# A change to a kernel

A Trainium2 kernel in raw Bass. Each change is traced through the code before it is run; then its result is given, and at the end why.

## The inputs

From the reference program:

~~~python
kernel_name = 'mk_gnn_resnorm_d4_gnn_r32_5c7e2c'
~~~

The reference program's inputs, by name, type and shape:

~~~text
x: float32 [3125, 96]
src: int32 [103125]
dst: int32 [103125]
edge_attr_96: float32 [103125, 96]
edge_weight: float32 [103125]
L0_gnn_weight: float32 [96, 96]
L0_gnn_bias: float32 [96]
L1_gnn_W1: float32 [96, 96]
L1_gnn_b1: float32 [96]
L1_gnn_W2: float32 [96, 96]
L1_gnn_b2: float32 [96]
L1_gnn_W3: float32 [96, 96]
L1_gnn_b3: float32 [96]
L2_gnn_W1: float32 [96, 96]
L2_gnn_b1: float32 [96]
L2_gnn_W2: float32 [96, 96]
L2_gnn_b2: float32 [96]
L2_gnn_gn1_w: float32 [96]
L2_gnn_gn1_b: float32 [96]
L2_gnn_gn1_a: float32 [96]
L2_gnn_gn2_w: float32 [96]
L2_gnn_gn2_b: float32 [96]
L2_gnn_gn2_a: float32 [96]
L3_gnn_Wq: float32 [96, 96]
L3_gnn_bq: float32 [96]
L3_gnn_Wk: float32 [96, 96]
L3_gnn_bk: float32 [96]
L3_gnn_We: float32 [96, 96]
L3_gnn_be: float32 [96]
L3_gnn_Wv: float32 [96, 96]
L3_gnn_bv: float32 [96]
~~~

## The kernel

This version passes the check below. Parts that the changes do not touch are left out, as marked.

~~~python
from contextlib import ExitStack
import numpy as np
import concourse.bass as bass
from concourse import mybir
F32 = mybir.dt.float32
BF16 = mybir.dt.bfloat16
I32 = mybir.dt.int32
ALU = mybir.AluOpType
ACT = mybir.ActivationFunctionType
AX = mybir.AxisListType
P = 128
HALF_P = P // 2
N = 3125
D = 96
E = 103125
HEADS = 8
HD = D // HEADS
NT = -(-N // P)
NPAD = NT * P
LAST = N - (NT - 1) * P
COLS = 3136
BANK = 512
# ... lines 23 to 25 left out
PB = 5
G = 8
NG = -(-E // (P * G))
ET = NG * G
# ... lines 30 to 33 left out
WINDOW = 8
REACH = 20
# ... lines 36 to 41 stand in the diff
Q4 = 4
# ... lines 43 to 45 left out
NQ = ET // Q4
SLOTS = 8
ROUNDS = NQ // SLOTS
ROWW = D + HEADS
# ... lines 50 to 56 left out
class Phase:
    def __init__(self, nc, stack, name):
        self.nc, self.stack, self.name, self.sems = nc, stack, name, []
# ... lines 60 to 63 left out
    def sb(self, name, shape, dt=F32):
        return self.stack.enter_context(self.nc.sbuf_tensor(f"{self.name}_{name}", shape, dt))
    def ps(self, name, shape):
        return self.stack.enter_context(self.nc.psum_tensor(f"{self.name}_{name}", shape, F32))
    def sem(self, name):
        self.sems.append(self.nc.alloc_semaphore(f"{self.name}_{name}"))
        return self.sems[-1]
# ... lines 71 to 86 left out
def reaches(step, n):
    return not isinstance(step, int) or step >= n
# ... lines 89 to 93 left out
        mem = Phase(nc, ctx, "build_adjacency")
# ... lines 95 to 106 left out
        before = mem.sb("before", [P, P], BF16)
# ... lines 108 to 138 left out
            def load(g, s):
                keys = key_dram[bass.ds(g * (G * P), G * P)].partition_broadcast(P)
                sp.dma_start(keyrow[:, s, :], keys).then_inc(row_landed[s], 16)
# ... lines 142 to 297 left out
def first_pass(nc, x_nm, adj, adj_count, adj_weight, x, agg):
    ctx = ExitStack()
    with ctx:
        mem = Phase(nc, ctx, "first_pass")
# ... lines 302 to 325 left out
            def load(t, s):
                sp.dma_start(pair[:, s], rows[bass.ds(t, 1)].squeeze(0)).then_inc(pair_landed[s], 16)
# ... lines 328 to 346 left out
            def split(t, s, use, first=False):
                act.wait_ge(pair_landed[s], 16 * (use + 1))
                if not first:
                    act.wait_ge(stored[s], 32 * use)
                    act.wait_ge(tiles_done, t - 1)
                nc.scalar.activation(count[:, s, :], pair[:, s, :, 0], ACT.Copy).then_inc(counts_ready, 1)
                act.wait_ge(odeg_ready, t + 1)
                nc.scalar.activation(osd[s][:], odeg[s][:], ACT.Sqrt).then_inc(osd_ready, 1)
# ... lines 355 to 380 left out
        def _(dve):
# ... lines 382 to 407 left out
            scale(NT - 1, 0, NT // 2)
# ... lines 409 to 415 stand in the diff
        counts = mem.sb("counts", [P, NT, P], BF16)
        hot_lo = [mem.sb(f"hot_lo{s}", [P, 4, G, P], BF16) for s in range(2)]
# ... lines 418 to 431 left out
        ps_four = [mem.ps(f"ps_four{s}", [P, 2, BANK]) for s in range(2)]
# ... lines 433 to 439 left out
        rest_ready = mem.sem("rest_ready")
        piece_ready = mem.sem("piece_ready")
# ... lines 442 to 447 stand in the diff
        multiplied = mem.sem("multiplied")
        added = mem.sem("added")
        block_done = mem.sem("block_done")
        converted = mem.sem("converted")
        last_converted = mem.sem("last_converted")
        weights_stored = [mem.sem(f"weights_stored{q}") for q in range(SLOTS_B)]
        counts_stored = mem.sem("counts_stored")
        heads_clear = mem.sem("heads_clear")
        tails_clear = mem.sem("tails_clear")
        overlap_clear = mem.sem("overlap_clear")
        folded = mem.sem("folded")
        odeg_ps = mem.sem("odeg_ps")
        odeg_ready = mem.sem("odeg_ready")
# ... lines 461 to 469 stand in the diff
                body(r, range(4))
# ... lines 471 to 473 left out
            body(LAST_ROUND, range(NG - (4 * LAST_ROUND - 2)))
        def slot(q):
# ... lines 476 to 482 stand in the diff
        def _(sp):
# ... lines 484 to 495 stand in the diff
            sp.wait_ge(x_loaded, 16)
            sp.wait_ge(last_converted, 5)
            sp.dma_start(c_blocks[NT - 1], last_counts.rearrange("p t c -> p (t c)")).then_inc(last_stored, 16)
        @block.gpsimd
        def _(pool):
            nc.gpsimd.iota(iota_i[:], pattern=[[1, PLACES]], base=0, channel_multiplier=0).then_inc(iota_ready, 1)
# ... lines 502 to 523 stand in the diff
            act.wait_ge(iota_ready, 1)
            nc.scalar.activation(lane_of[:], iota_i[:, 0:LANES + 1], ACT.Copy).then_inc(rows_ready, 1)
            act.wait_ge(rest_ready, 1)
            nc.scalar.activation(piece[:], parts[:, 2, :], ACT.Copy).then_inc(piece_ready, 1)
            nc.scalar.activation(tile_of[:], iota_i[:, 0:NT + 1], ACT.Copy).then_inc(rows_ready, 1)
            nc.scalar.activation(place_of[:], iota_i[:], ACT.Copy).then_inc(rows_ready, 1)
            act.wait_ge(hi_f_ready, 1)
            nc.scalar.activation(hi[:], hi_f[:], ACT.Copy).then_inc(hi_ready, 1)
            act.wait_ge(piece_ready, 1)
# ... lines 533 to 550 stand in the diff
                            done = nc.scalar.activation(hot_lo[s][:, 1 + part, j, :], hot_lo[s][:, 0, j, :], ACT.Copy,
# ... lines 552 to 564 stand in the diff
        def _(pe):
            pe.wait_ge(noughts_ready, 2)
            for k in range(54):
                nc.tensor.matmul(ps_four[k % 2][:, 0, 0:NT * REACH], nought[:], noughts[:], start=True, stop=True)
            def spots(g):
                why = "the first node of the place of a tile in the reach of its four, cut off at its end"
                _, at = nc.values_load_multi_w_load_instructions(in_reach[0:1, bass.ds(G * g, G)], engines=(mybir.EngineType.PE,), min_val=0,
                                                                 max_val=REACH - WINDOW, skip_runtime_bounds_check_because=why)
                return at
            def body(r, batches):
                for k in batches:
                    g, s = 4 * r - 2 + k, k % 2
                    at = spots(g)
                    for u in range(2):
                        q = 2 * g + u
# ... lines 580 to 585 stand in the diff
                        for m in range(Q4):
# ... lines 587 to 592 stand in the diff
                                                    start=isinstance(g, int) and g == 0 and e == 0, stop=is_last(g) and e == G - 1)
                            if is_last(g) and e == G - 1:
                                last.then_inc(odeg_ps, 1)
                            for part in range(3):
                                last = nc.tensor.matmul(cells[:, 1], hot_lo[s][:, 1 + part, e, :], hot[s][:, e, :],
                                                        start=False, stop=m == Q4 - 1 and part == 2)
                        last.then_inc(multiplied, 1)
            rounds(pe, body, 1)
        @block.vector
        def _(dve):
# ... lines 603 to 614 left out
            def pairs(a, n):
                return a.rearrange("p g (a two) -> p g a two", two=2)
# ... lines 617 to 624 left out
            def places(g, s, half):
                n, m = PLACES // 2, G // 2
                table = place2[:, bass.ds(g * G + half * m, m), :].unsqueeze(2).broadcast_to((P, m, n, 2))
# ... lines 628 to 632 left out
            def third(g, s):
                n = P // 2
                dve.wait_ge(lo_ready, g + 1)
                nc.vector.tensor_tensor(pairs(hot_lo[s][:, 3, :, :], n), pairs(hot_lo[s][:, 0, :, :], n), same(third2, g, n), ALU.mult)
# ... lines 637 to 669 stand in the diff
                    more = not is_last(g)
                    at = ats[2 * (k - batches[0]):]
                    closes = k == 0 and reaches(r, 2)
                    folds = closes and r % SLOTS_B == 2
# ... lines 674 to 714 left out
            nc.vector.tensor_scalar(ci[:], ps_odeg[:, 0:NT], 1.0, None, ALU.max).then_inc(odeg_ready, 1)
            dve.wait_ge(added, NQ)
            fold(LAST_ROUND + 1)
            dve.wait_ge(folded, (LAST_ROUND - 1) // SLOTS_B + 1)
# ... lines 719 to 729 stand in the diff
    W_SLOTS, C_SLOTS = 4, 4
    CHUNKS = NT // PB
    D3 = 3 * D
# ... lines 733 to 741 stand in the diff
        z = mem.sb("z", [P, D])
        aggT = [mem.sb(f"aggT{s}", [D + 1, LANES]) for s in range(2)]
# ... lines 744 to 767 left out
        wrow = mem.sb("wrow", [NT, NT, LANES])
        wsum = mem.sb("wsum", [NT, LANES])
# ... lines 770 to 774 left out
        deg = [mem.ps(f"deg{s}", [P, BANK]) for s in range(2)]
        ps_out = [deg[0], deg[1], acc[1], prod[1]]
        loaded = mem.sem("loaded")
        first_loaded = mem.sem("first_loaded")
# ... lines 779 to 785 stand in the diff
        g_ready = mem.sem("g_ready")
        column_ready = mem.sem("column_ready")
        no_in_ready = mem.sem("no_in_ready")
        wsum_ready = mem.sem("wsum_ready")
# ... lines 790 to 829 left out
# ... lines 830 to 839 stand in the diff
# ... lines 840 to 846 left out
        def chunk(c):
            return slice(PB * c, PB * (c + 1))
# ... lines 849 to 851 left out
        def _(sp):
            def load(j):
                if count_job(j):
                    n, s = c_index(j), c_index(j) % C_SLOTS
                    if n >= C_SLOTS:
                        before = n - C_SLOTS if n - C_SLOTS < NT else n - C_SLOTS + 3 * NT
                        sp.wait_ge(acc_done, before + 1)
                    sp.dma_start(c_tab[s][:].rearrange("p t c -> p (t c)"), c_blocks[j % NT]).then_inc(c_landed[s], 16)
                else:
                    n, s = w_index(j), w_index(j) % W_SLOTS
# ... lines 862 to 889 stand in the diff
            sp.dma_start(q3_dram[N:N + P, :], none_b[:]).then_inc(tables_stored, 16)
            for c in range(CHUNKS):
# ... lines 892 to 900 left out
                sp.dma_start(q3_dram[area, :].rearrange("(t p) c -> p t c", p=L), g3[0:L, chunk(c), 0:D3]).then_inc(tables_stored, 16)
            sp.wait_ge(tables_stored, 16 * (2 + 2 * CHUNKS))
        @block.gpsimd
# ... lines 904 to 913 stand in the diff
            nc.gpsimd.memset(none[:], 0.0).then_inc(none_ready, 1)
            nc.gpsimd.memset(none_b[:], 0.0).then_inc(none_ready, 1)
            for c in range(CHUNKS - 1):
# ... lines 917 to 928 left out
                nc.gpsimd.tensor_tensor(g3[0:L, chunk(c), 2 * D:D3], left, g3[0:L, chunk(c), D:2 * D], ALU.subtract).then_inc(q3_ready, 1)
        @block.scalar
        def _(act):
            def split(n, source):
                nc.scalar.copy(g3[0:L, chunk(n % CHUNKS), 0:D], source).then_inc(piece_ready, 1)
            def split_on(n):
                act.wait_ge(rest_ready, n + 1)
# ... lines 936 to 942 stand in the diff
                nc.scalar.activation(cj[0:L, b:b + 1], cj[0:L, b:b + 1], ACT.Sqrt).then_inc(cj_sqrt, 1)
                act.wait_ge(no_in_ready, b + 1)
                nc.scalar.activation(no_msg[b % 2][0:L], x[0:L, b, :], ACT.Copy, scale=no_in[0:L, b:b + 1]).then_inc(no_msg_ready, 1)
# ... lines 946 to 963 left out
            for k in range(PASSES):
                for b in range(NT):
# ... lines 966 to 974 left out
                    if k == 0:
                        if b > 0:
                            deviation(b - 1)
                        if b == W_DEG_AT:
# ... lines 979 to 985 stand in the diff
                            for late in range(b - 2, NT):
                                first_g(late)
# ... lines 988 to 1026 left out
        def _(pe):
# ... lines 1028 to 1082 left out
            for j in range(JOBS):
# ... lines 1084 to 1089 left out
                for t in range(NT):
                    last = main(j, t)
# ... lines 1092 to 1098 stand in the diff
                    if j >= 1 and not (b == 0 and k == 5):
# ... lines 1100 to 1147 left out
        def _(dve):
            def column(a, b):
                return a[0:L, b:b + 1]
            def spread(a, c):
                return a[0:L, chunk(c)].unsqueeze(2).broadcast_to((L, PB, D))
            def split(n, source):
                dve.wait_ge(piece_ready, 2 * n + 1)
                nc.vector.tensor_tensor(rest[n % 2][0:L], source, g3[0:L, chunk(n % CHUNKS), 0:D], ALU.subtract).then_inc(rest_ready, 1)
            def split_on(n):
                dve.wait_ge(piece_ready, 2 * n + 2)
                nc.vector.tensor_tensor(g3[0:L, chunk(n % CHUNKS), 2 * D:D3], rest[n % 2][0:L], g3[0:L, chunk(n % CHUNKS), D:2 * D],
                                        ALU.subtract).then_inc(g3_ready, 1)
# ... lines 1160 to 1166 stand in the diff
                nc.vector.memset(aggT[s][D:D + 1, :], 1.0)
            dve.drain()
            dve.sem_inc(consts_ready, 1)
            split_on(CHUNKS - 1)
            def sums(j):
# ... lines 1172 to 1176 left out
                if j < NT:
# ... lines 1178 to 1185 left out
                    nc.vector.scalar_tensor_tensor(h[j % 2][0:L], z[0:L], column(cj, b), no_msg[j % 2][0:L], ALU.mult, ALU.add).then_inc(h_ready, 1)
                else:
# ... lines 1188 to 1193 stand in the diff
                nc.vector.bn_stats(st[0:L], a[0:L])
                dve.drain()
# ... lines 1196 to 1201 stand in the diff
                nc.vector.tensor_scalar(x[0:L, b, :], a[0:L], mv[0:L, 0:1], sd[0:L], ALU.subtract, ALU.mult).then_inc(x_ready, 1)
            def finish(j):
# ... lines 1204 to 1222 left out
                nc.vector.tensor_tensor(z[0:L], x[0:L, b, :], g3[0:L, b, 0:D], ALU.subtract)
                dve.drain()
# ... lines 1225 to 1234 stand in the diff
                nc.vector.memset(pos[:], 1.0)
                dve.drain()
                nc.vector.tensor_scalar(pos[0:L], dis[0:L], 0.0, None, ALU.is_gt)
                nc.vector.tensor_scalar(dis[0:L], dis[0:L], 1e-30, None, ALU.max)
                dve.drain()
                dve.sem_inc(dis_max, 1)
# ... lines 1241 to 1312 left out
            for j in range(1, NT):
# ... lines 1314 to 1321 stand in the diff
            for j in range(NT, 4 * NT):
                finish(j)
                dve.drain()
            for i in range(2):
                first = (4 + i) * NT
# ... lines 1327 to 1363 left out
        mem = Phase(nc, ctx, "first_layer_out")
# ... lines 1365 to 1369 left out
        loop = mem.sb("loop", [P, NT, P])
# ... lines 1371 to 1475 left out
        mem = Phase(nc, ctx, "convolutions")
        table = mem.sb("table", [P, SLOTS, COLS])
# ... lines 1478 to 1527 left out
            def load(k, i, j):
                tile = tables[k].rearrange("(t p) c -> t p c", p=P)[bass.ds(SLOTS * i + j, 1)].squeeze(0)
                sp.dma_start(table[:, j, 0:N], tile[:, 0:N]).then_inc(table_landed[j], 16)
# ... lines 1531 to 1710 left out
def examine_edges(nc, src_i, dst_i, dst_cols, src_cols, dst_flat, w_cols, dstf_dram, key, dst_f, rel, minus_node, first_node,
                  in_reach, is_sorted, parts, hi_f, ring_col, strip, ident, eps):
    ctx = ExitStack()
    with ctx:
        mem = Phase(nc, ctx, "examine_edges")
# ... lines 1716 to 1723 left out
        steps = mem.sb("steps", [P, NQ])
# ... lines 1725 to 1728 left out
        middle = mem.sb("middle", [P, 1])
# ... lines 1730 to 1741 stand in the diff
        w_loaded = mem.sem("w_loaded")
# ... lines 1743 to 1758 left out
        outside_ready = mem.sem("outside_ready")
# ... lines 1760 to 1771 left out
        def _(pool):
            nc.gpsimd.memset(zero[:], 0.0).then_inc(zero_ready, 1)
            nc.gpsimd.memset(middle[:], 0.5 - LANES).then_inc(middle_ready, 1)
            nc.gpsimd.iota(lane_i[:], pattern=[[1, 1]], base=0, channel_multiplier=1).then_inc(lane_ready, 1)
            nc.gpsimd.iota(block_i[:], pattern=[[LANES, NT + 2], [0, 2 * ROUND]], base=-LANES, channel_multiplier=0).then_inc(block_ready, 1)
            nc.gpsimd.memset(ident[:], 0.0)
            pool.drain()
            nc.gpsimd.affine_select(out=ident[:], in_=ident[:], compare_op=ALU.not_equal, fill=1.0, base=0,
# ... lines 1780 to 1787 stand in the diff
            act.wait_ge(dst_loaded, 16)
            nc.scalar.activation(first_node[:], dst_i[0:1, :].rearrange("p (q k) -> p q k", k=Q4)[:, :, 0], ACT.Copy)
            act.wait_ge(src_loaded, 16)
            nc.scalar.activation(key[:], src_i[:], ACT.Copy).then_inc(src_ready, 1)
# ... lines 1792 to 1795 left out
            nc.scalar.activation(fdst[:], fdst_i[:], ACT.Copy).then_inc(flat_ready, 1)
# ... lines 1797 to 1806 stand in the diff
            nc.scalar.activation(parts[:, 0, :], parts[:, 3, :].bitcast(BF16)[:, 0:ET], ACT.Copy)
        @block.tensor
        def _(pe):
# ... lines 1810 to 1812 left out
            pe.wait_ge(outside_ready, 2)
            nc.tensor.matmul(ps_out[:], ones[:, 0:1], outside[:], start=True, stop=True).then_inc(out_ps, 1)
        @block.vector
        def _(dve):
            def by_four(row):
                return row.rearrange("p (q k) -> p q k", k=Q4)
# ... lines 1819 to 1825 stand in the diff
# ... lines 1826 to 1846 left out
            nc.vector.scalar_tensor_tensor(ring_col[:], turn[:], -float(RING), by_four(dst_f[0:1])[:, :, 0], ALU.mult, ALU.add)
            dve.wait_ge(off_block_ready, 1)
            nc.vector.tensor_reduce(most[:, 0:1], off_block[:], AX.X, ALU.max)
# ... lines 1850 to 1867 stand in the diff
            nc.vector.reduce_sum(verdict[:], ps_out[:], axis=AX.X)
            dve.drain()
            nc.vector.tensor_scalar(is_sorted[:], verdict[:], 0.5, None, ALU.is_lt)
# ... lines 1871 to 1874 left out
        mem = Phase(nc, ctx, "attention_tables")
# ... lines 1876 to 1939 left out
        mem = Phase(nc, ctx, "attention_windowed")
# ... lines 1941 to 1992 left out
        L = LANES
# ... lines 1994 to 2001 left out
            def load(i, s):
                q = SLOTS * i + s
                if reaches(q, SLOTS):
                    sp.wait_ge(far_ready, q - SLOTS + 1)
                    sp.wait_ge(eq_ready, q - SLOTS + 1)
                sp.dma_start(attr[0:D, s, :], attr_T[:, bass.ds(q * (Q4 * P), Q4 * P)]).then_inc(edges_landed[s], 16)
                sp.dma_start(drow[:, s, :], dstf_dram[bass.ds(q * (Q4 * P), Q4 * P)].partition_broadcast(Q_LANES)).then_inc(edges_landed[s], 16)
                at = sp.value_load(first_node[0:1, bass.ds(q, 1)], min_val=0, max_val=N)
                sp.dma_start(q_rows[:, s, :], q3_rows[bass.ds(at * QPARTS, Q_LANES), :]).then_inc(edges_landed[s], 16)
# ... lines 2011 to 2245 left out
        mem = Phase(nc, ctx, "attention_general")
# ... lines 2247 to 2250 left out
        before = mem.sb("abefore", [P, P])
# ... lines 2252 to 2257 left out
        earlier = mem.sb("aearlier", [P, Q4])
# ... lines 2259 to 2294 left out
            def load(q, s, first=False):
                if not first:
                    sp.wait_ge(prep_ready, q - 1)
                    sp.wait_ge(e_ready, q - 1)
                sp.dma_start(attr[0:D, s, :], attr_T[:, bass.ds(q * (Q4 * P), Q4 * P)]).then_inc(edges_landed[s], 16)
                sp.dma_start(drow[:, s, :], dstf_dram[bass.ds(q * (Q4 * P), Q4 * P)].partition_broadcast(P)).then_inc(edges_landed[s], 16)
# ... lines 2301 to 2466 left out
        mem = Phase(nc, ctx, "attention_out")
# ... lines 2468 to 2501 left out
def build(nc, a):
    def dram(name, shape):
        return nc.dram_tensor(name, shape, F32).ap()
# ... lines 2505 to 2513 left out
    w_blocks = dram("w_blocks", [NT, P, NT * LANES])
    c_blocks = nc.dram_tensor("c_blocks", [NT, P, NT * P], BF16).ap()
    columns = [a[f"L2_gnn_{k}"] for k in ("b1", "gn1_w", "gn1_b", "gn1_a", "b2", "gn2_w", "gn2_b", "gn2_a")]
    with (
        nc.sbuf_tensor("ident", [P, P], F32) as ident,
        nc.sbuf_tensor("eps", [P, 2], F32) as eps,
        nc.sbuf_tensor("src_i", [P, ET], I32) as src_i,
        nc.sbuf_tensor("dst_i", [P, ET], I32) as dst_i,
        nc.sbuf_tensor("rel", [P, ET], F32) as rel,
        nc.sbuf_tensor("minus_node", [P, NQ], F32) as minus_node,
        nc.sbuf_tensor("first_node", [1, NQ], I32) as first_node,
        nc.sbuf_tensor("in_reach", [1, ET], I32) as in_reach,
        nc.sbuf_tensor("is_sorted", [1, 1], I32) as is_sorted,
        nc.sbuf_tensor("key", [P, ET], F32) as key,
# ... lines 2528 to 2554 stand in the diff
            build_adjacency(nc, key, dst_i, a["w_cols"], a["src_flat"], a["dst_flat"], key_dram, dstf_dram, adj)
            with nc.sbuf_tensor("w_deg", [P, NT], F32) as w_deg:
                with nc.sbuf_tensor("agg", [P, NPAD], F32) as agg:
# ... lines 2558 to 2563 left out
                with nc.sbuf_tensor("total_all", [P, NT, ROWW], F32) as total:
# ... lines 2565 to 2594 left out
    for name, value in given.items():
# ... lines 2596 to 2599 left out
    for name, value in arrays.items():
# ... lines 2601 to 2605 left out
~~~

## The check

Each version is built for the chip and then run in the instruction-level simulator with its race detector on. The run must end, and the outputs must be finite and agree with the reference within bounds. A version can fail by a data race, a semaphore race, a deadlock, NaN or inf, wrong values, a read of memory that it has not written, or a refusal by the build. The simulator fills memory that was never written with NaN and refuses most reads of bytes that still belong to an earlier tile. The race detector takes semaphore waits and drains, with what follows from them, as order. Queue order serves between TensorE's matmuls and transposes, except in the row-tile case below; on another engine it does not order a compute instruction's write after an earlier compute instruction's read, whatever the distance. It also counts as data races, when nothing orders them, two engines on one PSUM bank and 32-partition quadrant, reads included; two matmuls from different row tiles of one tiling mode into one bank and quadrant; and two Pool instructions in which different Q7 cores both read or both write the same 16 partitions, the cores being counted from each operand's start partition. A wait on an engine's compute instruction covers its earlier compute instructions. Most reads of SBUF or PSUM bytes last written under another tensor's name are refused, padding included.

## Change 1, to the kernel above

~~~diff
--- before.py
+++ after.py
@@ -36,6 +36,7 @@
 PLACES = NT * WINDOW
 LANES = N // NT
 SLOTS_B = 4
+FIRST_TABLES = 4
 RING = SLOTS_B * LANES
 ROUND = 16
 HALF_ROUND = ROUND // 2
@@ -409,7 +410,7 @@
             dve.wait_ge(tiles_done, NT)
             nc.vector.tensor_copy(agg[0:D + 2, HALF:N], acc[0:D + 2, HALF:N])
 def add_edges(nc, key, dst_f, ring_col, in_reach, parts, hi_f, strip, x_lanes, ident, ci, x, w_blocks, c_blocks, last_stored,
-              first_table, first_landed):
+              first_tables, first_landed, count_ring):
     ctx = ExitStack()
     with ctx:
         mem = Phase(nc, ctx, "add_edges")
@@ -442,6 +443,11 @@
         middle_ready = mem.sem("middle_ready")
         noughts_ready = mem.sem("noughts_ready")
         strip_clear = mem.sem("strip_clear")
+        ring_clear = mem.sem("ring_clear")
+        middle_done = mem.sem("middle_done")
+        copied = mem.sem("copied")
+        count_folded = mem.sem("count_folded")
+        ring_free = mem.sem("ring_free")
         lo_ready = mem.sem("lo_ready")
         hot_ready = mem.sem("hot_ready")
         parts_ready = mem.sem("parts_ready")
@@ -461,9 +467,8 @@
         osd_ready = mem.sem("osd_ready")
         block = ctx.enter_context(nc.Block())
         LAST_ROUND = NT
-        last_counts = hot_lo[1][:].rearrange("p v g c -> p (v g c)")[:, 0:NT * P].rearrange("p (t c) -> p t c", c=P)
-        BY_ACT = G // 2
-        CONVERT_AT = (5, 7, 8, 10, 11)
+        last_counts = hot_lo[0][:].rearrange("p v g c -> p (v g c)")[:, 0:NT * P].rearrange("p (t c) -> p t c", c=P)
+        BY_ACT = 3
         def rounds(eng, body, apart):
             body(0, range(2, 4))
             for r in range(1, apart):
@@ -476,7 +481,7 @@
             return slice((q % SLOTS_B) * LANES, (q % SLOTS_B + 1) * LANES)
         def last_part(n):
             some = slice(n * NT // 5, (n + 1) * NT // 5)
-            return last_counts[:, some, 0:LANES], strip[:, 0, some, slot(NT - 1)]
+            return last_counts[:, some, 0:LANES], count_ring[:, some, slot(NT - 1)]
         def is_last(g):
             return isinstance(g, int) and g == NG - 1
         @block.sync
@@ -484,12 +489,13 @@
             sp.dma_start(x[0:LANES], x_lanes).then_inc(x_loaded, 16)
             for b in range(NT - 1):
                 sp.wait_ge(block_done, b + 1)
-                sp.dma_start(w_blocks[b].rearrange("p (t c) -> p t c", c=LANES), strip[:, 1, :, slot(b)]).then_inc(weights_stored[b % SLOTS_B], 16)
+                sp.dma_start(w_blocks[b].rearrange("p (t c) -> p t c", c=LANES), strip[:, :, slot(b)]).then_inc(weights_stored[b % SLOTS_B], 16)
                 sp.wait_ge(converted, b + 1)
                 sp.dma_start(c_blocks[b], counts[:].rearrange("p t c -> p (t c)")).then_inc(counts_stored, 16)
-                if b == NT - 3:
-                    sp.wait_ge(counts_stored, 16)
-                    sp.dma_start(first_table[:].rearrange("p t c -> p (t c)"), c_blocks[0]).then_inc(first_landed, 16)
+                q = b - (NT - 8)
+                if 0 <= q < FIRST_TABLES:
+                    sp.wait_ge(counts_stored, 16 * (q + 1))
+                    sp.dma_start(first_tables[q][:].rearrange("p t c -> p (t c)"), c_blocks[q]).then_inc(first_landed[q], 16)
             for q in range(SLOTS_B):
                 sp.wait_ge(weights_stored[q], 16 * -(-(NT - 1 - q) // SLOTS_B))
             sp.wait_ge(counts_stored, 16 * (NT - 1))
@@ -502,22 +508,41 @@
             nc.gpsimd.memset(nought[:], 0.0).then_inc(noughts_ready, 1)
             nc.gpsimd.memset(noughts[:], 0.0).then_inc(noughts_ready, 1)
             pool.wait_ge(hi_f_ready, 1)
-            nc.gpsimd.memset(strip[:, :, :, slot(1)], 0.0).then_inc(strip_clear, 1)
-            nc.gpsimd.memset(strip[:, :, :, slot(2).start:RING + REACH], 0.0).then_inc(strip_clear, 1)
-            def clear(b, table, columns, done):
-                nc.gpsimd.memset(strip[:, table, :, slot(b)][:, :, columns], 0.0).then_inc(done, 1)
-            head, tail = slice(0, REACH), slice(REACH, LANES)
-            for b in range(NT - 2):
-                if b % SLOTS_B == 0:
-                    pool.wait_ge(folded, b // SLOTS_B + 1)
-                    nc.gpsimd.memset(strip[:, :, :, RING:RING + REACH], 0.0).then_inc(overlap_clear, 1)
-                pool.wait_ge(converted, b + 1)
-                clear(b, 0, head, heads_clear)
-                pool.wait_ge(weights_stored[b % SLOTS_B], 16 * (b // SLOTS_B + 1))
-                clear(b, 1, head, heads_clear)
-                clear(b, 0, tail, tails_clear)
-                clear(b, 1, tail, tails_clear)
-            pool.wait_ge(block_done, NT)
+            nc.gpsimd.memset(count_ring[:, :, 0:REACH], 0.0)
+            nc.gpsimd.memset(count_ring[:, :, RING:RING + REACH], 0.0).then_inc(ring_clear, 1)
+            nc.gpsimd.memset(strip[:, :, slot(1)], 0.0).then_inc(strip_clear, 1)
+            nc.gpsimd.memset(strip[:, :, slot(2).start:RING + REACH], 0.0).then_inc(strip_clear, 1)
+            def groups_of(b):
+                return min(8 * (b + 2) - 4, NQ)
+            def fold_counts(b):
+                pool.wait_ge(added, groups_of(b))
+                pool.wait_ge(copied, groups_of(b))
+                nc.gpsimd.tensor_tensor(count_ring[:, :, 0:REACH], count_ring[:, :, 0:REACH], count_ring[:, :, RING:RING + REACH],
+                                        ALU.add).then_inc(count_folded, 1)
+                pool.wait_ge(count_folded, b // SLOTS_B + 1)
+            for b in range(NT - 1):
+                first = b % SLOTS_B == 0
+                if first:
+                    fold_counts(b)
+                    nc.gpsimd.memset(count_ring[:, :, RING:RING + REACH], 0.0)
+                pool.wait_ge(block_done, b + 1)
+                pool.wait_ge(added, groups_of(b))
+                pool.wait_ge(copied, groups_of(b))
+                if b > 0:
+                    pool.wait_ge(counts_stored, 16 * b)
+                nc.gpsimd.tensor_copy(counts[:, :, 0:LANES], count_ring[:, :, slot(b)]).then_inc(converted, 1)
+                if first:
+                    pool.wait_ge(converted, b + 1)
+                    nc.gpsimd.memset(count_ring[:, :, 0:REACH], 0.0)
+                pool.sem_inc(ring_free, 1)
+                if b < NT - 2:
+                    if first:
+                        pool.wait_ge(folded, b // SLOTS_B + 1)
+                        nc.gpsimd.memset(strip[:, :, RING:RING + REACH], 0.0).then_inc(overlap_clear, 1)
+                    pool.wait_ge(weights_stored[b % SLOTS_B], 16 * (b // SLOTS_B + 1))
+                    nc.gpsimd.memset(strip[:, :, slot(b)][:, :, 0:REACH], 0.0).then_inc(heads_clear, 1)
+                    nc.gpsimd.memset(strip[:, :, slot(b)][:, :, REACH:LANES], 0.0).then_inc(tails_clear, 1)
+            fold_counts(NT - 1)
             nc.gpsimd.tensor_copy(*last_part(4)).then_inc(last_converted, 1)
         @block.scalar
         def _(act):
@@ -533,18 +558,21 @@
             nc.scalar.activation(parts[:, 1, :], piece[:], ACT.Copy).then_inc(middle_ready, 1)
             nc.scalar.activation(middle2[:], piece[:].unsqueeze(2).broadcast_to((P, ET, 2)), ACT.Copy).then_inc(middle_ready, 1)
             act.wait_ge(middle_ready, 1)
-            def convert(r, n):
-                if n == 0:
-                    act.wait_ge(block_done, r - 1)
-                    if reaches(r, 3):
-                        act.wait_ge(counts_stored, 16 * (r - 2))
-                some = slice(n * NT // 5, (n + 1) * NT // 5)
-                done = nc.scalar.activation(counts[:, some, 0:LANES], strip[:, 0, some, bass.ds((r + 2) % SLOTS_B * LANES, LANES)], ACT.Copy)
-                if n == 4:
-                    done.then_inc(converted, 1)
+            def column(q, n):
+                why = "a node number less RING times the multiples of RING up to it"
+                _, at = nc.values_load_multi_w_load_instructions(ring_col[0:1, bass.ds(q, n)], engines=(mybir.EngineType.Activation,),
+                                                                 min_val=0, max_val=RING - 1, skip_runtime_bounds_check_because=why)
+                return at
+            def copy_counts(q, at):
+                act.wait_ge(multiplied, q + 1)
+                cells = ps_four[at[1]][:, 0, 0:NT * REACH].rearrange("p (t n) -> p t n", n=REACH)[:, :, 1:REACH]
+                nc.scalar.activation(count_ring[:, :, 1:RING + REACH][:, :, bass.ds(at[0], REACH - 1)], cells, ACT.Copy).then_inc(copied, 1)
             def body(r, batches):
                 for k in batches:
                     g, s = 4 * r - 2 + k, k % 2
+                    later_batch = reaches(g, 1)
+                    if later_batch:
+                        at = column(2 * g - 2, 2)
                     act.wait_ge(lo_ready, g + 1)
                     for j in range(G):
                         for part in range(2 if j < BY_ACT else 1):
@@ -552,13 +580,22 @@
                                                         scale=parts[:, part, bass.ds(g * G + j, 1)])
                         if j % 2 == 1:
                             done.then_inc(parts_ready, 1)
-                            u = 4 * k + j // 2
-                            if u in CONVERT_AT and reaches(r, 2):
-                                convert(r, CONVERT_AT.index(u))
+                        if j == 1 and k == batches[0]:
+                            if isinstance(r, int) and r == 0:
+                                act.wait_ge(ring_clear, 1)
+                        if later_batch and j == 1:
+                            copy_counts(2 * g - 2, (at[0], 0))
+                        if later_batch and j == 5:
+                            copy_counts(2 * g - 1, (at[1], 1))
+                        if j == 5 and k == batches[0] and reaches(r, 3):
+                            act.wait_ge(ring_free, r - 2)
             rounds(act, body, 3)
+            at = column(2 * NG - 2, 2)
+            for u in range(2):
+                copy_counts(2 * NG - 2 + u, (at[u], u))
             act.wait_ge(odeg_ready, 1)
             nc.scalar.activation(ci[:], ci[:], ACT.Sqrt).then_inc(osd_ready, 1)
-            act.wait_ge(block_done, NT)
+            act.wait_ge(count_folded, -(-NT // SLOTS_B))
             for n in (0, 1):
                 nc.scalar.copy(*last_part(n)).then_inc(last_converted, 1)
         @block.tensor
@@ -580,6 +617,7 @@
                         pe.wait_ge(hot_ready, q + 1)
                         if reaches(q, 2):
                             pe.wait_ge(added, q - 1)
+                            pe.wait_ge(copied, q - 1)
                         both = ps_four[u]
                         for table in range(2):
                             nc.tensor.matmul(both[:, table, 0:NT * REACH], nought[:], noughts[:], start=True, stop=False)
@@ -587,6 +625,8 @@
                             e = Q4 * u + m
                             if m % 2 == 0:
                                 pe.wait_ge(parts_ready, 4 * g + e // 2 + 1)
+                            if e == BY_ACT:
+                                pe.wait_ge(middle_done, g + 1)
                             cells = both[:, :, 0:NT * REACH].rearrange("p c (t n) -> p c t n", n=REACH)[:, :, :, bass.ds(at[e], WINDOW)]
                             nc.tensor.matmul(cells[:, 0], hot_lo[s][:, 0, e, :], hot[s][:, e, :], start=False, stop=m == Q4 - 1)
                             last = nc.tensor.matmul(ps_odeg[:], hot_lo[s][:, 0, e, :], hot_hi[s][:, e, :],
@@ -637,33 +677,40 @@
             def middle(g, s):
                 n, m = P // 2, G - BY_ACT
                 table = middle2[:, bass.ds(g * G + BY_ACT, m), :].unsqueeze(2).broadcast_to((P, m, n, 2))
-                nc.vector.tensor_tensor(pairs(hot_lo[s][:, 2, BY_ACT:G, :], n), pairs(hot_lo[s][:, 0, BY_ACT:G, :], n), table, ALU.mult)
+                nc.vector.tensor_tensor(pairs(hot_lo[s][:, 2, BY_ACT:G, :], n), pairs(hot_lo[s][:, 0, BY_ACT:G, :], n), table, ALU.mult).then_inc(middle_done, 1)
             def columns(g, n):
                 why = "a node number less RING times the multiples of RING up to it"
                 _, at = nc.values_load_multi_w_load_instructions(ring_col[0:1, bass.ds(2 * g, n)], engines=(mybir.EngineType.DVE,),
                                                                  min_val=0, max_val=RING - 1, skip_runtime_bounds_check_because=why)
                 return at
             def add(q, u, at):
-                cells = strip[:, :, :, bass.ds(at, REACH)]
+                cells = strip[:, :, bass.ds(at, REACH)]
+                new = ps_four[u][:, :, 0:NT * REACH].rearrange("p c (t n) -> p c t n", n=REACH)
                 if reaches(q, 1):
                     dve.wait_ge(added, q)
                 dve.wait_ge(multiplied, q + 1)
-                nc.vector.tensor_tensor(cells, cells, ps_four[u][:, :, 0:NT * REACH].rearrange("p c (t n) -> p c t n", n=REACH),
-                                        ALU.add).then_inc(added, 1)
+                nc.vector.tensor_tensor(cells, cells, new[:, 1], ALU.add)
+                if reaches(q, 1):
+                    dve.wait_ge(copied, q)
+                first = count_ring[:, :, bass.ds(at, 1)]
+                nc.vector.tensor_tensor(first, first, new[:, 0, :, 0:1], ALU.add).then_inc(added, 1)
             def finish(r):
-                loop = strip[0:LANES, 1, bass.ds(r - 2, 1), slot(r + 2)].squeeze(1)
+                loop = strip[0:LANES, bass.ds(r - 2, 1), slot(r + 2)].squeeze(1)
                 nc.vector.tensor_tensor(loop, loop, ident[0:LANES, 0:LANES], ALU.add).then_inc(block_done, 1)
             def fold(r):
-                nc.vector.tensor_tensor(strip[:, :, :, 0:REACH], strip[:, :, :, 0:REACH], strip[:, :, :, RING:RING + REACH],
+                nc.vector.tensor_tensor(strip[:, :, 0:REACH], strip[:, :, 0:REACH], strip[:, :, RING:RING + REACH],
                                         ALU.add).then_inc(folded, 1)
             def body(r, batches):
                 if r < 2:
                     dve.wait_ge(strip_clear, r + 1)
+                if r == 0:
+                    dve.wait_ge(ring_clear, 1)
                 if reaches(r, 3):
-                    dve.wait_ge(heads_clear, 2 * (r - 2))
+                    dve.wait_ge(ring_free, r - 2)
+                    dve.wait_ge(heads_clear, r - 2)
                     dve.wait_ge(overlap_clear, (r - 3) // SLOTS_B + 1)
                 if reaches(r, 4):
-                    dve.wait_ge(tails_clear, 2 * (r - 3))
+                    dve.wait_ge(tails_clear, r - 3)
                 ats = columns(4 * r - 2 + batches[0], 2 * len(batches))
                 for k in batches:
                     g, s = 4 * r - 2 + k, (k + 1) % 2
@@ -719,11 +766,11 @@
             finish(LAST_ROUND + 1)
             dve.wait_ge(osd_ready, 1)
             nc.vector.reciprocal(ci[:], ci[:])
-            dve.wait_ge(block_done, NT)
+            dve.wait_ge(count_folded, -(-NT // SLOTS_B))
             for n in (2, 3):
                 nc.vector.tensor_copy(*last_part(n)).then_inc(last_converted, 1)
 def graph_layers(nc, w_blocks, c_blocks, weights, rows, columns, kvq_w, kvq_b, kv_dram, q3_dram, ident, ci, x, eps, last_stored,
-                 strip, first_table, first_landed):
+                 strip, first_tables, first_landed):
     PASSES = 6
     JOBS = PASSES * NT
     WEIGHTED = (1, 2, 3)
@@ -733,9 +780,9 @@
     ctx = ExitStack()
     with ctx:
         mem = Phase(nc, ctx, "graph_layers")
-        c_tab = [first_table] + [mem.sb(f"c_tab{s}", [P, NT, P], BF16) for s in range(1, C_SLOTS)]
+        c_tab = first_tables
         g3 = mem.sb("g3", [P, NT, D3 + 2], BF16)
-        y5 = [mem.sb(f"y5_{s}", [P, PB, D]) for s in range(2)]
+        y5 = [mem.sb(f"y5_{s}", [P, PB, D]) for s in range(3)]
         rest = [mem.sb(f"rest{s}", [P, PB, D]) for s in range(2)]
         h = [mem.sb(f"h{s}", [P, D]) for s in range(2)]
         y = [mem.sb(f"y{s}", [P, D]) for s in range(2)]
@@ -779,7 +826,7 @@
         wrow_loaded = mem.sem("wrow_loaded")
         consts_ready = mem.sem("consts_ready")
         w_landed = [mem.sem(f"w_landed{s}") for s in range(W_SLOTS)]
-        c_landed = [first_landed] + [mem.sem(f"c_landed{s}") for s in range(1, C_SLOTS)]
+        c_landed = first_landed
         rest_ready = mem.sem("rest_ready")
         piece_ready = mem.sem("piece_ready")
         g3_ready = mem.sem("g3_ready")
@@ -830,10 +877,11 @@
         q3_ready = mem.sem("q3_ready")
         last_q3_ready = mem.sem("last_q3_ready")
         tables_stored = mem.sem("tables_stored")
-        mem.sems.extend((last_stored, first_landed))
+        mem.sems.extend([last_stored] + first_landed)
         block = ctx.enter_context(nc.Block())
         L = LANES
-        W_DEG_AT = 17
+        W_DEG_AT = 18
+        W_SUM_PARTS = 8
         xT = w_tab[3][:].rearrange("p t c -> p (t c)")
         def kvq(c):
             at = (c % 2) * PB * D3
@@ -862,28 +910,23 @@
                     if n >= W_SLOTS:
                         sp.wait_ge(acc_done, j - W_SLOTS + 1)
                     sp.dma_start(w_tab[s][:].rearrange("p t c -> p (t c)"), w_blocks[j % NT]).then_inc(w_landed[s], 16)
-            load(1)
             sp.dma_start(wsb[0][0:D], weights[0]).then_inc(first_loaded, 16)
             sp.dma_start(wsb[0][D:D + 1], rows[0].unsqueeze(0)).then_inc(first_loaded, 16)
-            load(2)
-            load(3)
             for k in range(1, PASSES):
                 sp.dma_start(wsb[k][0:D], weights[k]).then_inc(loaded, 16)
             for k in range(1, 4):
                 sp.dma_start(bias_row[k][:], rows[k].partition_broadcast(P)).then_inc(loaded, 16)
+            sp.dma_start(w_blocks[NT - 1].rearrange("p (t c) -> p t c", c=L), strip[:, :, 0:L]).then_inc(last_stored, 16)
+            load(4)
+            load(5)
             for k in range(8):
                 sp.dma_start(cols[:, k:k + 1], columns[k].unsqueeze(1)).then_inc(loaded, 16)
             sp.dma_start(wkvq[0:D, :], kvq_w).then_inc(loaded, 16)
             sp.dma_start(wkvq[D:D + 1, :], kvq_b).then_inc(loaded, 16)
-            last_weights = strip[:, 1, :, 0:L]
-            for j in range(4, 4 + 5):
-                load(j)
-                some = chunk(j - 4)
-                sp.dma_start(w_blocks[NT - 1].rearrange("p (t c) -> p t c", c=L)[:, some, :], last_weights[:, some, :]).then_inc(last_stored, 16)
-            load(9)
-            sp.wait_ge(last_stored, 16 * 6)
+            load(6)
+            sp.wait_ge(last_stored, 16 * 2)
             sp.dma_start(wrow[:], w_blocks[:, L + 1, :].rearrange("b (t c) -> b t c", c=L)).then_inc(wrow_loaded, 16)
-            for j in range(10, JOBS):
+            for j in range(7, JOBS):
                 load(j)
             sp.wait_ge(none_ready, 2)
             sp.dma_start(kv_dram[N:NPAD, :], none[0:NPAD - N, :]).then_inc(tables_stored, 16)
@@ -904,10 +947,10 @@
         def _(pool):
             nc.gpsimd.memset(g3[:, :, D3:D3 + 2], 1.0).then_inc(column_ready, 1)
             def scaled(c):
-                if c >= 2:
-                    pool.wait_ge(piece_ready, 2 * (c - 2) + 1)
-                    pool.wait_ge(rest_ready, c - 1)
-                nc.gpsimd.tensor_tensor(y5[c % 2][0:L], x[0:L, chunk(c), :], ci[0:L, chunk(c)].unsqueeze(2).broadcast_to((L, PB, D)),
+                if c >= 3:
+                    pool.wait_ge(piece_ready, 2 * (c - 3) + 1)
+                    pool.wait_ge(rest_ready, c - 2)
+                nc.gpsimd.tensor_tensor(y5[c % 3][0:L], x[0:L, chunk(c), :], ci[0:L, chunk(c)].unsqueeze(2).broadcast_to((L, PB, D)),
                                         ALU.mult).then_inc(hT_ready, 1)
             for c in range(CHUNKS):
                 scaled(c)
@@ -936,7 +979,7 @@
                 nc.scalar.copy(g3[0:L, chunk(n % CHUNKS), D:2 * D], rest[n % 2][0:L]).then_inc(piece_ready, 1)
             for n in range(CHUNKS):
                 act.wait_ge(hT_ready, n + 1)
-                split(n, y5[n % 2][0:L])
+                split(n, y5[n % 3][0:L])
                 split_on(n)
             def own_rows(b):
                 act.wait_ge(cj_max, b + 1)
@@ -979,7 +1022,7 @@
                             act.wait_ge(dis_max, 1)
                             nc.scalar.activation(dis[:], dis[:], ACT.Sqrt).then_inc(dis_sqrt, 1)
                         if b > W_DEG_AT:
-                            for late in range(min(4 * (b - W_DEG_AT - 1), b - 3), min(4 * (b - W_DEG_AT), b - 2)):
+                            for late in range(min(4 * (b - W_DEG_AT - 1), b - 3), b - 2 if b == NT - 1 else min(4 * (b - W_DEG_AT), b - 2)):
                                 first_g(late)
                         if b == NT - 1:
                             deviation(b)
@@ -1092,7 +1135,7 @@
                     if t == NT - 1:
                         last.then_inc(acc_done, 1)
                     if j == W_DEG_AT and t == 23:
-                        pe.wait_ge(wsum_ready, 5)
+                        pe.wait_ge(wsum_ready, W_SUM_PARTS)
                         nc.tensor.transpose(deg[1][0:L, 0:NT], wsum[:], ident[0:NT, 0:NT]).then_inc(w_deg_ps, 1)
                     at = (6, 10) if not count_job(j) else (11, 19) if k == 0 else (8, 16)
                     fresh = b == 0 and k in (4, 5)
@@ -1160,7 +1203,7 @@
                 dve.drain()
             for c in range(CHUNKS):
                 dve.wait_ge(hT_ready, c + 1)
-                split(c, y5[c % 2][0:L])
+                split(c, y5[c % 3][0:L])
                 if c > 0:
                     split_on(c - 1)
             for s in range(2):
@@ -1188,6 +1231,10 @@
                     nc.vector.reduce_sum(h[j % 2][0:L], pieces, axis=AX.X).then_inc(sums_read, 1)
                     dve.drain()
                     dve.sem_inc(h_ready, 1)
+            def weight_sums(n):
+                dve.wait_ge(wrow_loaded, 16)
+                some = slice(n * L // W_SUM_PARTS, (n + 1) * L // W_SUM_PARTS)
+                nc.vector.reduce_sum(wsum[:, some], wrow[:, :, some].rearrange("b t c -> b c t"), axis=AX.X).then_inc(wsum_ready, 1)
             def normalise(j, n):
                 b = j % NT
                 a = y[j % 2]
@@ -1196,6 +1243,8 @@
                 nc.vector.bn_aggr(mv[0:L], st[0:L])
                 dve.drain()
                 dve.sem_inc(var_ready, 1)
+                if j < NT and 0 <= j - (W_DEG_AT - 2 - W_SUM_PARTS) < W_SUM_PARTS:
+                    weight_sums(j - (W_DEG_AT - 2 - W_SUM_PARTS))
                 dve.wait_ge(sd_ready, n + 1)
                 nc.vector.reciprocal(sd[0:L], sd[0:L])
                 dve.drain()
@@ -1225,10 +1274,6 @@
                 nc.vector.tensor_copy(g3[0:L, b, D:2 * D], z[0:L])
                 dve.drain()
                 nc.vector.tensor_tensor(g3[0:L, b, 2 * D:D3], z[0:L], g3[0:L, b, D:2 * D], ALU.subtract).then_inc(g3_ready, 1)
-            def weight_sums(n):
-                dve.wait_ge(wrow_loaded, 16)
-                some = slice(n * L // 5, (n + 1) * L // 5)
-                nc.vector.reduce_sum(wsum[:, some], wrow[:, :, some].rearrange("b t c -> b c t"), axis=AX.X).then_inc(wsum_ready, 1)
             def degrees():
                 dve.wait_ge(w_deg_ps, 1)
                 nc.vector.tensor_scalar(dis[0:L], deg[1][0:L, 0:NT], 1.0, None, ALU.add)
@@ -1314,8 +1359,6 @@
                 sums(j)
                 finish(j - 1)
                 dve.drain()
-                if W_DEG_AT - 6 <= j < W_DEG_AT - 1:
-                    weight_sums(j - W_DEG_AT + 6)
                 if j == W_DEG_AT:
                     degrees()
             finish(NT - 1)
@@ -1730,12 +1773,13 @@
         least = mem.sb("least", [P, 1])
         turn = mem.sb("turn", [1, NQ])
         start = mem.sb("start", [1, NQ])
-        most = mem.sb("most", [P, 3])
-        limit = mem.sb("limit", [P, 3])
-        outside = mem.sb("outside", [P, 4])
+        ahead = mem.sb("ahead", [P, NQ])
+        most = mem.sb("most", [P, 4])
+        limit = mem.sb("limit", [P, 4])
+        outside = mem.sb("outside", [P, 5])
         verdict = mem.sb("verdict", [1, 1])
         ps_first = mem.ps("ps_first", [P, 2 * BANK])
-        ps_out = mem.ps("ps_out", [1, 4])
+        ps_out = mem.ps("ps_out", [1, 5])
         dst_loaded = mem.sem("dst_loaded")
         src_loaded = mem.sem("src_loaded")
         flat_loaded = mem.sem("flat_loaded")
@@ -1780,8 +1824,8 @@
                                     pattern=[[-1, P]], channel_multiplier=1).then_inc(ident_ready, 1)
         @block.scalar
         def _(act):
-            def clear(table, q):
-                nc.scalar.activation(strip[:, table, :, q * LANES:(q + 1) * LANES],
+            def clear(q):
+                nc.scalar.activation(strip[:, :, q * LANES:(q + 1) * LANES],
                                      zero[:].unsqueeze(2).broadcast_to((P, NT, LANES)), ACT.Copy)
             act.wait_ge(block_ready, 1)
             nc.scalar.activation(block_f[:], block_i[:], ACT.Copy).then_inc(block_f_ready, 1)
@@ -1797,10 +1841,10 @@
             act.wait_ge(w_loaded, 16)
             nc.scalar.activation(parts[:, 3, :].bitcast(BF16)[:, 0:ET], parts[:, 2, :], ACT.Copy).then_inc(high_ready, 1)
             act.wait_ge(zero_ready, 1)
-            clear(0, 0)
+            clear(0)
             act.wait_ge(steps_ready, 1)
             nc.scalar.activation(minus_node[:], steps[:], ACT.Identity, scale=-1.0, bias=lane[:])
-            clear(1, 0)
+            clear(1)
             act.wait_ge(reach_ready, 1)
             nc.scalar.activation(in_reach[:], reach[0:1], ACT.Copy)
             act.wait_ge(high_ready, 1)
@@ -1819,7 +1863,7 @@
             nc.vector.memset(ones[:], 1.0)
             nc.vector.memset(eps[:, 0:1], LN_EPS)
             nc.vector.memset(eps[:, 1:2], GN_EPS)
-            for n, value in enumerate((LANES - 0.5, -1.0, WINDOW - 1.0)):
+            for n, value in enumerate((LANES - 0.5, -1.0, WINDOW - 1.0, REACH - 1.0)):
                 nc.vector.memset(limit[:, n:n + 1], value)
             dve.wait_ge(lane_ready, 1)
             nc.vector.tensor_copy(lane[:], lane_i[:])
@@ -1850,18 +1894,21 @@
             dve.wait_ge(first_ps, 1)
             nc.vector.tensor_copy(steps[:], by_four(ps_first[:, 0:ET])[:, :, 0]).then_inc(steps_ready, 1)
             dve.wait_ge(steps_ready, 1)
+            nc.vector.tensor_copy(ahead[:, 0:1], steps[:, 0:1])
+            nc.vector.tensor_tensor(ahead[:, 1:NQ], steps[:, 1:NQ], steps[:, 0:NQ - 1], ALU.subtract)
             nc.vector.tensor_tensor(by_four(reach[:]), by_four(ps_first[:, 0:ET]), steps[:].unsqueeze(2).broadcast_to((P, NQ, Q4)), ALU.subtract)
             nc.vector.tensor_tensor(by_four(rel[:]), by_four(dst_f[:]), steps[:].unsqueeze(2).broadcast_to((P, NQ, Q4)), ALU.subtract)
             dve.drain()
             nc.vector.tensor_scalar(reach[:], reach[:], 0.0, float(REACH - WINDOW), ALU.max, ALU.min).then_inc(reach_ready, 1)
+            nc.vector.tensor_reduce(most[:, 3:4], ahead[:], AX.X, ALU.max)
             dve.wait_ge(reach_ready, 1)
             nc.vector.tensor_tensor(dst_f[:], rel[:], reach[:], ALU.subtract)
             dve.drain()
             nc.vector.tensor_reduce(most[:, 2:3], dst_f[:], AX.X, ALU.max)
             nc.vector.tensor_reduce(least[:], dst_f[:], AX.X, ALU.min)
             dve.drain()
-            nc.vector.tensor_tensor(outside[:, 0:3], most[:], limit[:], ALU.is_gt).then_inc(outside_ready, 1)
-            nc.vector.tensor_scalar(outside[:, 3:4], least[:], 0.0, None, ALU.is_lt).then_inc(outside_ready, 1)
+            nc.vector.tensor_tensor(outside[:, 0:4], most[:], limit[:], ALU.is_gt).then_inc(outside_ready, 1)
+            nc.vector.tensor_scalar(outside[:, 4:5], least[:], 0.0, None, ALU.is_lt).then_inc(outside_ready, 1)
             dve.wait_ge(src_ready, 1)
             nc.vector.tensor_scalar(hi_f[:], key[:], 1.0 / LANES, -0.496, ALU.mult, ALU.add)
             dve.wait_ge(out_ps, 1)
@@ -2528,27 +2575,29 @@
         nc.sbuf_tensor("dst_f", [P, ET], F32) as dst_f,
         nc.sbuf_tensor("ci", [P, NT], F32) as ci,
         nc.sbuf_tensor("x", [P, NT, D], F32) as x,
-        nc.sbuf_tensor("first_table", [P, NT, P], BF16) as first_table,
+        ExitStack() as until_layers,
         ExitStack() as until_added,
     ):
-        strip = until_added.enter_context(nc.sbuf_tensor("strip", [P, 2, NT, RING + REACH], F32))
+        first_tables = [until_layers.enter_context(nc.sbuf_tensor(f"first_table{q}", [P, NT, P], BF16)) for q in range(FIRST_TABLES)]
+        count_ring = until_added.enter_context(nc.sbuf_tensor("count_ring", [P, NT, RING + REACH], BF16))
         parts = until_added.enter_context(nc.sbuf_tensor("parts", [P, 4, ET], F32))
         hi_f = until_added.enter_context(nc.sbuf_tensor("hi_f", [P, ET], F32))
         ring_col = until_added.enter_context(nc.sbuf_tensor("ring_col", [1, NQ], I32))
+        strip = until_added.enter_context(nc.sbuf_tensor("strip", [P, NT, RING + REACH], F32))
         examine_edges(nc, src_i, dst_i, a["dst_cols"], a["src_cols"], a["dst_flat"], a["w_cols"], dstf_dram, key, dst_f, rel, minus_node, first_node,
                       in_reach, is_sorted, parts, hi_f, ring_col, strip, ident, eps)
         in_order = nc.values_load(is_sorted[0:1, 0:1], min_val=0, max_val=1)
         with nc.If(in_order == 1):
             last_stored = nc.alloc_semaphore("last_stored")
-            first_landed = nc.alloc_semaphore("first_landed")
+            first_landed = [nc.alloc_semaphore(f"first_landed{q}") for q in range(FIRST_TABLES)]
             add_edges(nc, key, dst_f, ring_col, in_reach, parts, hi_f, strip, a["x_lanes"], ident, ci, x, w_blocks, c_blocks, last_stored,
-                      first_table, first_landed)
+                      first_tables, first_landed, count_ring)
             until_added.close()
             graph_layers(nc, w_blocks, c_blocks,
                          [a[k] for k in ("L0_gnn_weight", "L1_gnn_W1", "L1_gnn_W2", "L1_gnn_W3", "L2_gnn_W1", "L2_gnn_W2")],
                          [a[k] for k in ("L0_gnn_bias", "L1_gnn_b1", "L1_gnn_b2", "L1_gnn_b3")], columns, a["kvq_w"], a["kvq_b"],
                          kv_dram, q3_dram, ident, ci, x, eps, last_stored,
-                         strip, first_table, first_landed)
+                         strip, first_tables, first_landed)
             attention_windowed(nc, a["attr_T"], a["we"], src_i, rel, minus_node, first_node, dstf_dram, kv_dram, q3_dram,
                                ident, x, eps, a["out"])
         with nc.Else():
~~~

### Trace

1. Hunks in order.
- FIRST_TABLES=4 is added.
- add_edges takes `first_tables`, a list `first_landed` and `count_ring`.
- New semaphores: ring_clear, middle_done, copied, count_folded, ring_free.
- last_counts moves to hot_lo[0]; BY_ACT becomes 3; last_part reads count_ring.
- Sync: w stores come from the single-table strip, and four tables are preloaded at b=17..20.
- Pool: clears, folds and converts count_ring.
- ACT: convert is removed; copy_counts reads ps_four[u][:, 0] into count_ring.
- PE: also waits for copied and middle_done.
- DVE: add splits into a strip add (PSUM table 1) and a one-column count add (PSUM table 0); new waits in body.
- graph_layers: c_tab is the preloaded list, y5 has 3 slots, the strip store is one DMA, W_DEG_AT=18, and weight sums come in 8 parts.
- examine_edges: `ahead`, a fourth limit, ps_out [1,5], strip clears for one table.
- build: new allocation order.

2. Sizes. NT=25, LANES=125, RING=500, NG=101, NQ=202. The touched global buffers were 6400 + 104000 = 110400 bytes per partition. They are now 4*6400 + 26000 + 52000 = 103600. That total shrinks. last_counts needs 3200 bf16 of the 4096 in hot_lo[0].

3. Does overwriting lose counts? Copy q writes columns at+1..at+19, and DVE adds column at. The destinations are sorted, so group q has nothing above the first node of q+1, except in that shared column. `limit` 19.0 on `ahead` keeps the next first node within the 19 copied columns. No column between them is skipped, and no stale one is exposed. Group 0 starts within 0:REACH, which Pool clears before `ring_clear`. At the wrap, q near 499 puts its tail in 500..518, the next group lands in a cleared head, and the fold adds both. Small integer counts are exact in bf16.

4. Can ACT reach the head before its memset is done? `pool.sem_inc(ring_free, 1)` follows a memset with no drain, and a sequencer increment is no completion signal. For b=0, the strip memsets follow and raise heads_clear. DVE round 3 waits `heads_clear` 1 before it raises block_done to 2, and Pool waits for that before ring_free 2. Head columns are first rewritten around q=33, in ACT round 4, behind `ring_free` 2. The missing drain is thus covered by that longer chain.

5. Pool counts. b=0 waits 12 groups, b=23 waits 196, and the final fold waits min(204,202)=202. There are folds at b=0,4,...,20 plus the last, which makes 7, and the waits ask for -(-25//4)=7. Round r gates q=8r-5 on ring_free r-2, and Pool's b=r-2 needs copies through 8r-5. The copy needs only the previous Pool block, so no cycle shows in these lines. Store b waits converted b+1, and conversion b waits counts_stored 16*b, so `counts` is not overwritten early.

6. Now the two PSUM readers. ps_four[u] is [P,2,512] fp32, so table 0 is one 2 KiB bank and table 1 the next. ACT does:
`act.wait_ge(multiplied, q + 1)`, then reads `ps_four[at[1]][:, 0, ...]` and increments copied.
DVE does:
`dve.wait_ge(multiplied, q + 1)`, the strip add from `new[:, 1]`, then `dve.wait_ge(copied, q)`, then reads `new[:, 0, :, 0:1]` and increments added.
The strip add uses bank 1 of the pair while ACT uses bank 0, and those are different banks. The count add uses bank 0 of the same pair.
Does the copied wait order it after copy q? For q=0 there is no wait at all. For q=1, copied>=1 means only copy 0 is complete; copy 1 makes it 2. For q=100, copied>=100 covers copies 0..99. For q=201, copied>=201 covers 0..200, and copy 201 makes it 202. The wait is always one short of the copy of the same group. It protects the SBUF column written by copy q-1, which is a different purpose.

7. Could ACT be ordered after DVE instead? copy_counts never waits for `added`. Inside the loop it follows `act.wait_ge(lo_ready, g + 1)`, and whether DVE makes that after the older add is in left-out lines. The tail settles it: after rounds, ACT calls copy_counts(200) and copy_counts(201) with only `multiplied` waits. Its last lo_ready wait is 101, for g=100. PE needs that lo and the parts to multiply groups 200 and 201, so DVE raised it before `multiplied` reached 202 and hence before add 201. It cannot place add 201 before copy 201. `ring_free` does not either. Copy 201 on ACT and the one-column add of 201 on DVE therefore both read bank 0 of ps_four[1], all quadrants, with nothing between them. The Trainium skill's PSUM page says that ScalarE and VectorE reads of one bank and quadrant collide, disjoint columns or not, and that colliding readers mostly get wrong data. The check counts these reads.

8. SBUF side of the same pair: DVE touches column at, ACT at+1 onward, so there is no overlap. PE's overwrite at q+2 waits both `added` and `copied` at q+1 or more, so that side is closed.

9. The end of add_edges. last_part writes hot_lo[0], which g=100 (k=2, s=0) used. count_folded 7 implies added 202, hence all multiplies done. That closes.

10. graph_layers. Tables 0..3 are preloaded; load(4) waits acc_done 1. last_stored reaches 16+16=32, matching `16 * 2`. Weight sums run at j=8..15 and PE waits 8 at job 18. first_g at b=19..24 covers 0..21, then 22..24. y5 slot c%3 waits piece_ready 2(c-3)+1 and rest_ready c-2, the right user. The freed strip is still read by the store; what lies at its new offset depends on left-out allocations, so that is not settled here.

11. examine_edges: most, limit and outside columns 0..3 are written, least goes to column 4, and ps_out is [1,5]. `ahead` is drained before its reduction.

12. Weighing: the bookkeeping of the ring holds. The unordered bank-0 reads by ACT and DVE for one group are certain in the order relation, at the latest for q=201 and probably from the first groups. The strip overlay is only possible. The forecast is a data race reported as a PSUM bank conflict in add_edges.

Verdict before the run: it fails with a data race (chance of passing: 9 in 100).

### Result

The version failed with a data race.

~~~text
PsumBankConflict: PSUM bank conflict (core 0): DVE READ(add_edges_ps_four0) and the earlier Activation READ(add_edges_ps_four0) both use PSUM bank 0, partitions 0-31, and nothing orders them: the earlier instruction is Activation instruction #34 and engine DVE is only synchronized with Activation instructions through #25.
Prior Instruction I-646 : ACT Activation out=[dt.bfloat16@count_ring_set:R[Activation_tmp_644][[13000, 128], [520, 25], [1, 19]]] in=[dt.float32@add_edges_ps_four0_set+1:[[1024, 128], [20, 25], [1, 19]], 0, 1, 0] func=ActivationFunctionType.Copy  update:S[add_edges_copied]++1
Current Instruction I-3091 : DVE TensorTensor out=[dt.bfloat16@count_ring_set:R[DVE_tmp_3094][[13000, 128], [520, 25]]] in=[dt.bfloat16@count_ring_set:R[DVE_tmp_3094][[13000, 128], [520, 25]], dt.float32@add_edges_ps_four0_set:[[1024, 128], [20, 25]]] op=AluOpType.add  update:S[add_edges_added]++1
~~~

## Trying a fix

Steps 6 and 7 found it. The gap of nine fits q=0: `multiplied` 1 covers Activation through group 0's j=3 activation, #25; eight later activations lead to copy 0, #34. Making add q wait for `copied` q+1, from q=0 on, orders all such pairs.

~~~diff
--- before.py
+++ after.py
@@ -691,6 +691,5 @@
                 dve.wait_ge(multiplied, q + 1)
                 nc.vector.tensor_tensor(cells, cells, new[:, 1], ALU.add)
-                if reaches(q, 1):
-                    dve.wait_ge(copied, q)
+                dve.wait_ge(copied, q + 1)
                 first = count_ring[:, :, bass.ds(at, 1)]
                 nc.vector.tensor_tensor(first, first, new[:, 0, :, 0:1], ALU.add).then_inc(added, 1)
~~~

Every count add now follows its own copy, so the two reads of bank 0 cannot meet; the older column protection is included. The new risk is a cycle: copies 2g and 2g+1 need `lo_ready` g+2. Copy 0 ran before add 0 in the failed run, so the vector queue likely raises it first. The final copies need only `multiplied`. The strip's overlay in graph_layers rests on left-out lines and remains the main doubt. Chance of passing: 75 in 100.

The patched version failed with a data race.

~~~text
RaceCondition: Single-core race (core 0)
WRITE(count_ring) without proper synchronization with prior op WRITE(count_ring) which is Activation instruction #34, but this WRITE is only synchronized with Activation instructions through #29.
Prior Instruction I-646 : ACT Activation out=[dt.bfloat16@count_ring_set:R[Activation_tmp_644][[13000, 128], [520, 25], [1, 19]]] in=[dt.float32@add_edges_ps_four0_set+1:[[1024, 128], [20, 25], [1, 19]], 0, 1, 0] func=ActivationFunctionType.Copy  update:S[add_edges_copied]++1
Current Instruction I-659 : ACT Activation out=[dt.bfloat16@count_ring_set:R[Activation_tmp_657][[13000, 128], [520, 25], [1, 19]]] in=[dt.float32@add_edges_ps_four1_set+1:[[1024, 128], [20, 25], [1, 19]], 0, 1, 0] func=ActivationFunctionType.Copy  update:S[add_edges_copied]++1
~~~

### A second try, on top of the first

The first fault is gone: the run passes the bank-0 reads of `ps_four0`, and a second fault that it hid now shows. Both instructions of the message are Activation copies: I-646, reading `ps_four0`, is #34, and I-659, reading `ps_four1`, follows. Each writes 19 columns of `count_ring` from its own `at`+1, and the next group starts at most 19 columns on, so the ranges can overlap. Inside `copy_counts`, copy q waits only for `multiplied` q+1; PE had waited for `copied` q-1, which covers copies up to q-2. For q=1 the order reaches #29, nine less four activations after #25, so group 0's last. `copy_counts`, added by the change, lacks a wait for copy q-1, and the later copy must win in the shared columns. Waiting there for `copied` q serves the loop and the final two copies alike.

~~~diff
--- before.py
+++ after.py
@@ -565,4 +565,6 @@
                 return at
             def copy_counts(q, at):
+                if reaches(q, 1):
+                    act.wait_ge(copied, q)
                 act.wait_ge(multiplied, q + 1)
                 cells = ps_four[at[1]][:, 0, 0:NT * REACH].rearrange("p (t n) -> p t n", n=REACH)[:, :, 1:REACH]
~~~

Copy q now starts after copy q-1 has completed, which orders every overlapping write of `count_ring` by Activation. The awaited copy stands earlier in the same queue, so the wait adds no cycle; the condition leaves out q=0. Count adds already wait for the previous `added`, and Pool's folds and clears are chained. What remains doubtful is a further hidden fault, mainly the overlay of the strip in graph_layers, which rests on left-out lines. Chance of passing: 74 in 100.

The patched version passed the check.

The pass confirms both waits together. They cure both faults and keep the split; the patched version was not run on a chip. Each column add loses its overlap with its own copy; the strip add may still overlap the copy. The second try's "nine less four activations after #25" is miscounted: #29 lies four activations after #25 and five before #34. The tries' guesses about left-out lines, the order of `lo_ready` and the strip's overlay, met no objection. No other printed place needs the same mending.

## Why change 1 failed

Two engines on one PSUM bank and quadrant need an order, reads included; the rule comes from the first message and the PSUM page. Before the change DVE alone read both tables of `ps_four`, in one add, and ACT took the counts for `convert` from `strip`. That page measured ScalarE and VectorE reads returning wrong data, so a chip run would be harmed where they overlap in time; this kernel was not run on one.

The second rule comes from the second message: for the check, outside TensorE, queue order alone does not order two writes of one engine to the same bytes. No run here shows whether two such ScalarE writes can land out of order on a chip. Before the change ACT's `convert` wrote disjoint fifths of `counts`, and the next block waited for `counts_stored`.

The trace in hindsight. Steps 6 and 7 decided the first fault; the tail argument at q=201 was sound, though the run met the fault far earlier. The second fault was missed: step 8 closes the SBUF side between DVE and ACT, but not between two copies on ACT, and step 12's "the bookkeeping of the ring holds" is therefore false. Step 3 relies on the later copy winning the shared columns and looks for no wait behind that.

Step 3 also writes "q near 499" where it needs the column: `at` is near 499, and q ends at 201.

Step 5 is false in "Round r gates q=8r-5 on ring_free r-2": copy 8r-5 is issued at j==5 just before that wait, so the first gated copy is 8r-4. The conclusion of no cycle survives.

Step 7 partly rested on left-out lines but avoided needing them through the tail. Step 10 left the strip overlay open; the pass of the patched version, which keeps it, removes it as a checker fault only.

To carry over. When one engine's PSUM read is split between ACT and DVE, check for each group that the two reads of a shared bank and quadrant are ordered, for example by one reader waiting for the other's increment of that same group; a wait on the previous group, placed for an SBUF column, leaves the shared bank unordered even where the columns are disjoint. Then check each engine other than TensorE against itself: where its successive writes overlap, the later one needs a drain or a wait, direct or through a chain, that covers the earlier one.
